# A change to a kernel

A Trainium2 kernel in raw Bass. Each change is traced through the code before it is run; then its result is given, and at the end why.

## The inputs

From the reference program:

~~~python
kernel_name = 'mk_adj_ffn_d1_adj_r2_55d0ba'
~~~

The reference program's inputs, by name, type and shape:

~~~text
x: float32 [4096, 256]
adj: float32 [4096, 4096]
L0_gnn_W: float32 [256, 256]
L0_gnn_b: float32 [256]
L0_ffn_W_fc1: float32 [512, 256]
L0_ffn_b_fc1: float32 [512]
L0_ffn_W_in: float32 [2048, 512]
L0_ffn_conv_w: float32 [1024, 4]
L0_ffn_conv_b: float32 [1024]
L0_ffn_W_xproj: float32 [64, 1024]
L0_ffn_W_dt: float32 [1024, 32]
L0_ffn_b_dt: float32 [1024]
L0_ffn_A_log: float32 [1024, 16]
L0_ffn_D: float32 [1024]
L0_ffn_W_out: float32 [512, 1024]
L0_ffn_W_fc2: float32 [256, 512]
L0_ffn_b_fc2: float32 [256]
~~~

## The kernel

This version passes the check below. Parts that the changes do not touch are left out, as marked.

~~~python
from contextlib import ExitStack
import numpy as np
import concourse.bass as bass
from concourse import mybir
F32 = mybir.dt.float32
ACT = mybir.ActivationFunctionType
ALU = mybir.AluOpType
AX_X = mybir.AxisListType.X
P = 128
N = 4096
C = 256
DM = 512
DI = 1024
NS = 16
R = 32
T = 512
NCH = N // T
TB = T // P
CT = DI // P
G = 4
NG = CT // G
FT = C // P
KT = DM // P
# ... lines 24 to 35 stand in the diff
    def next(self):
        self.n += 1
        return self.base + self.n
    def value(self):
        return self.base + self.n
    def enter(self, k):
        self.start, self.base = self.n, k * self.per
    def leave(self, times):
# ... lines 44 to 57 stand in the diff
CONV_AT = [38, 43, 48, 53, 66, 72, 79, 86]
OUT_LOW_AT = [74, 77, 81, 84]
Z_HIGH_AT = [88, 90, 92, 94]
DBC_AT = [99, 101, 103, 105]
# ... lines 62 to 80 stand in the diff
T_PER = NG * STEPS * TB
def build(nc, t):
    nc.disable_value_cache = True
    ctx = ExitStack()
    with ctx:
        def sb(name, *shape):
            return ctx.enter_context(nc.sbuf_tensor(name, [P, *shape], F32))
        def sem(name):
            return ctx.enter_context(nc.semaphore(name))
# ... lines 90 to 99 left out
        convb = sb("convb", CT)
        bdt = sb("bdt", CT)
        dpar = sb("dpar", CT)
        amat = sb("amat", CT, NS)
        gnn_b = sb("gnn_b", C)
# ... lines 105 to 112 stand in the diff
        mv = sb("mv", TB, 2)
        st = sb("st", TB, 6)
        rstd = sb("rstd", TB)
        xlnT = sb("xlnT", 2 * FT, T)
        xo = sb("xo", 2, TB, C)
        upre = sb("upre", 2, T + 3)
        hist = sb("hist", CT, 3)
        dbc = sb("dbc", T)
        ccol = sb("ccol", NCH * TB, NS)
        bcast = sb("bcast", B_SLOTS, T)
        state = sb("state", NS, CT)
        yT = sb("yT", TB, G * P)
# ... lines 125 to 135 stand in the diff
        wfc1 = big[:, 12288:13312].rearrange("p (m f) -> p m f", m=KT)
        wfc2T = big[:, 13312:14336].rearrange("p (m o) -> p m o", m=KT)
        gnn_w = yT[:, 0, :].rearrange("p (f o) -> p f o", f=FT)
        bfc1 = yT[:, 1, 0:KT]
        rows = big2[:, :].rearrange("p (b n) -> p b n", b=2)
# ... lines 141 to 153 stand in the diff
        act_const = sem("act_const")
        rows_landed = [sem(f"rows_landed{i}") for i in range(2)]
        stat_ready = sem("stat_ready")
        pow_done = sem("pow_done")
        xn_ready = sem("xn_ready")
        xj_landed = [sem(f"xj_landed{i}") for i in range(SETUP_SLOTS)]
        adj0_landed = [sem(f"adj0_landed{i}") for i in range(SETUP_SLOTS)]
        rows_free = sem("rows_free")
        xw_stored = [sem(f"xw_stored{i}") for i in range(SETUP_SLOTS)]
        a_full = sem("a_full")
        a_free = sem("a_free")
        d_full = sem("d_full")
        d_free = sem("d_free")
        t_full = sem("t_full")
# ... lines 168 to 173 stand in the diff
        xo_ready = sem("xo_ready")
        var_ready = sem("var_ready")
        rstd_ready = sem("rstd_ready")
# ... lines 177 to 180 left out
        skip_ready = sem("skip_ready")
        silu_u = sem("silu_u")
# ... lines 183 to 192 left out
        saved = sem("saved")
# ... lines 194 to 212 left out
        def _(sp):
            sp.sem_inc(out_stored, 32)
            for dst, src in CONSTS:
                sp.dma_start(dst, src).then_inc(const_landed, 16)
            sp.wait_ge(pool_const, 2)
            for dst, src in PADDED:
                sp.dma_start(dst, src).then_inc(const_landed, 16)
            with sp.Fori(0, NJ // SETUP_SLOTS) as jp:
                for b in range(SETUP_SLOTS):
# ... lines 222 to 247 stand in the diff
                if not last:
                    sp.wait_ge(silu_u, (k + 1) * CT)
                    load_own(k + 1)
# ... lines 251 to 260 stand in the diff
                        load_b(k, j + B_SLOTS)
                    elif not last:
                        load_b(k + 1, j + B_SLOTS - NG * NS)
# ... lines 264 to 271 stand in the diff
            chunk(0, first=True)
            with sp.Fori(1, NCH - 2) as k:
                chunk(k)
            chunk(NCH - 2, pre=False)
            chunk(NCH - 1, last=True)
            store_out(NCH - 1, last=True)
            sp.wait_ge(out_stored, 16 * (NCH + 2))
        @block.gpsimd
        def _(pool):
# ... lines 281 to 283 left out
            nc.gpsimd.memset(state[:], 0.0).then_inc(pool_const, 1)
# ... lines 285 to 307 left out
            def delta_du(c, i):
                pool.wait_ge(soft_ready, c * CT + i + 1)
                nc.gpsimd.tensor_tensor(delta[:, i, :], delta[:, i, :], du[:, i, :], ALU.add).then_inc(delta_ready, 1)
                pool.wait_ge(delta_ready, c * CT + i + 1)
                nc.gpsimd.tensor_tensor(du[:, i, :], delta[:, i, :], u[:, i, :], ALU.mult).then_inc(du_ready, 1)
            def drive_of(k, g, s, q):
                unit = (g * NS + s) * G + q
                if q == 0:
                    pool.wait_ge(b_landed[s % B_SLOTS], (k * (NG * NS // B_SLOTS) + (g * NS + s) // B_SLOTS + 1) * 16)
                if s == 0:
                    pool.wait_ge(du_ready, (k + 1) * CT + g * G + q + 1)
                pool.wait_ge(scanned, k * UNITS + unit + 1 - DRV_SLOTS + SCAN_FREE)
                nc.gpsimd.tensor_tensor(drive[:, unit % DRV_SLOTS, :], du[:, g * G + q, :], bcast[:, s % B_SLOTS, :],
                                        ALU.mult).then_inc(drive_ready, 1)
            def chunk(k, last=False):
                for g in range(NG):
                    for s in range(NS):
                        for q in range(G):
                            x = (g * STEPS + s + 1) * TB + q
# ... lines 327 to 336 stand in the diff
            for i in range(G):
                delta_du(0, i)
            chunk(0)
            with pool.Fori(1, NCH - 1) as k:
                chunk(k)
            chunk(NCH - 1, last=True)
        @block.scalar
        def _(act):
# ... lines 345 to 360 stand in the diff
            nc.scalar.activation(bin_c[:], src[:, 0:2 * CT], ACT.Copy).then_inc(a_free, 1)
            for i in range(CT):
                src = take()
                nc.scalar.activation(wout_c[:, i, :], src[:, 0:C], ACT.Copy).then_inc(a_free, 1)
            a.per = SETUP_SLOTS * 3
            with act.Fori(0, NJ // SETUP_SLOTS) as jp:
                a.enter(jp)
                for b in range(SETUP_SLOTS):
                    j = jp * SETUP_SLOTS + b
                    src = take()
                    nc.scalar.activation(win_c[:, b % FT, bass.ds((jp * 2 + b // FT) * P, P)], src[:, 0:P], ACT.Copy).then_inc(a_free, 1)
                    src = take()
                    nc.scalar.activation(xnT[:, b, :], src[:, 0:C], ACT.Copy).then_inc(a_free, 1)
# ... lines 374 to 380 stand in the diff
                    act.dma_start(xw_dram[bass.ds(j * P, P), :], xws[:, b, :]).then_inc(xw_stored[b], 16)
                a.leave(NJ // SETUP_SLOTS)
            a.per = A_PER
            for b in range(SETUP_SLOTS):
# ... lines 385 to 394 stand in the diff
                                     ACT.Copy).then_inc(a_free, 1)
            def in_out(k, i):
                src = take()
                act.wait_ge(hist_saved, k * CT + i + 1)
                nc.scalar.activation(upre[:, i % 2, 0:3], hist[:, i, :], ACT.Copy)
                nc.scalar.activation(upre[:, i % 2, 3:T + 3], src[:], ACT.Identity, bias=bin_c[:, i:i + 1]).then_inc(a_free, 1)
                wait_taken()
                nc.scalar.activation(hist[:, i, :], upre[:, i % 2, T:T + 3], ACT.Copy).then_inc(hist_saved, 1)
            def conv_out(i):
                src = take()
                nc.scalar.activation(u[:, i, :], src[:], ACT.Identity, bias=convb[:, i:i + 1]).then_inc(a_free, 1)
            def dbc_out(k):
                src = take()
                act.wait_ge(b_stored, (k + 1) * 16)
                nc.scalar.activation(dbc[:], src[:], ACT.Copy).then_inc(a_free, 1)
                wait_taken()
                act.dma_start(b_dram[bass.ds(k, 1)].rearrange("o s t -> (o s) t"), dbc[R:R + NS, :]).then_inc(b_stored, 16)
# ... lines 412 to 418 left out
            def softplus_terms(i):
# ... lines 420 to 422 left out
                nc.scalar.activation(delta[:, i, :], src[:], ACT.Relu, bias=bdt[:, i:i + 1]).then_inc(a_free, 1)
                act.wait_ge(act_self, v)
                nc.scalar.activation(du[:, i, :], du[:, i, :], ACT.Exp, scale=-1.0).then_inc(act_self, 1)
                act.wait_ge(act_self, me.next())
                nc.scalar.activation(du[:, i, :], du[:, i, :], ACT.Ln, bias=1.0).then_inc(soft_ready, 1)
            def z_out(c):
                src = take()
                nc.scalar.activation(zs[:, c % G, :], src[:], ACT.Identity, bias=bin_c[:, CT + c:CT + c + 1]).then_inc(a_free, 1)
            def exp_tables():
                nc.scalar.preload_act_table_set("natural_log_exp_and_others")
            def silu_of_z():
                for q in range(G):
                    nc.scalar.activation(zs[:, q, :], zs[:, q, :], ACT.Silu).then_inc(silu_z, 1)
            def silu_of_u(half):
                for i in range(half * G, (half + 1) * G):
                    nc.scalar.activation(u[:, i, :], u[:, i, :], ACT.Silu).then_inc(silu_u, 1)
            def skip_term(k, g):
                n = g * STEPS
                act.wait_ge(t_full, k * T_PER + n * TB)
                act.wait_ge(saved, (k + 1) * (NG * NS) + g * NS - 1)
                for q in range(G):
                    nc.scalar.activation(hbuf[:, n % 2, q, :], u[:, g * G + q, :], ACT.Copy,
                                         scale=dpar[:, g * G + q:g * G + q + 1]).then_inc(skip_ready, 1)
            def start_y(k, g, b):
                act.wait_ge(t_full, k * T_PER + g * STEPS * TB + b + 1 + TB)
                nc.scalar.activation(yT[:, b, :], bank_t[b % 2][:], ACT.Copy).then_inc(t_free, 1)
# ... lines 449 to 461 stand in the diff
                        act.wait_ge(drive_ready, k * UNITS + DRIVE_FREE)
                    softplus_terms(G + DT_HIGH_AT.index(y))
                if y in Z_LOW_AT:
                    if y == Z_LOW_AT[0] and not first:
                        act.wait_ge(d_full, k * D_PER + 2 + 1)
# ... lines 467 to 471 left out
                if y in Z_HIGH_AT:
                    if y == Z_HIGH_AT[0]:
                        act.wait_ge(d_full, k * D_PER + (8 if last else 10) + 1)
                    z_out(G + Z_HIGH_AT.index(y))
                if x == SILU_HIGH_AT and last:
                    wait_taken()
                    silu_of_z()
                    exp_tables()
# ... lines 480 to 486 stand in the diff
                    in_out(k + 1, IN_AT.index(y))
                if y - 1 in CONV_AT:
                    if y - 1 == CONV_AT[0]:
                        act.wait_ge(du_ready, (k + 1) * CT + G)
                    if y - 1 == CONV_AT[G]:
                        act.wait_ge(du_ready, (k + 2) * CT)
                        act.wait_ge(skip_ready, (k + 1) * CT)
# ... lines 494 to 506 left out
                    c_out(k + 1)
                if y in DT_LOW_AT:
# ... lines 509 to 515 stand in the diff
                            x = (g * STEPS + r) * TB + q
                            if r:
                                if r == 1:
                                    act.wait_ge(delta_ready, k * CT + g * G + q + 1)
# ... lines 520 to 526 stand in the diff
                            elif not first:
                                save_state(k - 1, NG - 1, NS - 1)
                            act.wait_ge(silu_u, (k + 1) * CT)
# ... lines 530 to 537 stand in the diff
                in_out(0, i)
                conv_out(i)
            wait_taken()
# ... lines 541 to 557 stand in the diff
            a = Tally(A_PER)
# ... lines 559 to 573 stand in the diff
            for c in range(2 * CT):
                for m in range(KT):
                    mm = nc.tensor.matmul(dst[:, c:c + 1], winT[:, m, c * P:(c + 1) * P], bfc1[:, m:m + 1],
                                          start=(m == 0), stop=(m == KT - 1))
            mm.then_inc(a_full, 1)
            for i in range(CT):
                dst = fill_a()
                for m in range(KT):
                    mm = nc.tensor.matmul(dst[:, 0:C], woutM[:, m, i * P:(i + 1) * P], wfc2T[:, m, :],
# ... lines 583 to 589 stand in the diff
                a.enter(jp)
                for b in range(SETUP_SLOTS):
                    j = jp * SETUP_SLOTS + b
                    dst = fill_a()
                    for m in range(KT):
                        mm = nc.tensor.matmul(dst[:, 0:P], wfc1[:, m, (b % FT) * P:(b % FT + 1) * P],
                                              winT[:, m, bass.ds((jp * 2 + b // FT) * P, P)], start=(m == 0), stop=(m == KT - 1))
                    mm.then_inc(a_full, 1)
                    pe.wait_ge(xn_ready, j + 1)
                    dst = fill_a()
                    for f in range(FT):
                        mm = nc.tensor.transpose(dst[:, f * P:(f + 1) * P], xj[:, b, f * P:(f + 1) * P], ident[:])
                    mm.then_inc(a_full, 1)
                    turned = a.value()
                    dst = fill_a()
                    wait_a(turned)
                    for f in range(FT):
                        mm = nc.tensor.matmul(dst[:, 0:C], xnT[:, b, f * P:(f + 1) * P], gnn_w[:, f, :],
                                              start=(f == 0), stop=(f == FT - 1))
                    mm.then_inc(a_full, 1)
# ... lines 610 to 638 stand in the diff
                        c = (2 * h + b) * P
                        mm = nc.tensor.transpose(dst[:, b * C + f * P:b * C + (f + 1) * P], gT[:, f, c:c + P], ident[:])
                mm.then_inc(d_full, 1)
            def xln_turn(k, f):
                pe.wait_ge(xln_ready, (k + 1) * TB)
                dst = fill_a()
                for b in range(TB):
                    mm = nc.tensor.transpose(dst[:, b * P:(b + 1) * P], xin[:, b, f * P:(f + 1) * P], ident[:])
                mm.then_inc(a_full, 1)
            def in_product(k, c):
                dst = fill_a()
                for f in range(FT):
                    mm = nc.tensor.matmul(dst[:], win_c[:, f, c * P:(c + 1) * P],
                                          xlnT[:, bass.ds((k % 2) * FT + f, 1), :].rearrange("p o t -> p (o t)"),
                                          start=(f == 0), stop=(f == FT - 1))
                mm.then_inc(a_full, 1)
            def conv(i, half):
# ... lines 656 to 662 stand in the diff
                    mm.then_inc(a_full, 1)
# ... lines 664 to 670 stand in the diff
                if part == 3:
                    mm.then_inc(a_full, 1)
            def c_turn():
                dst = fill_a()
                wait_a(a.value() - 1)
                for b in range(TB):
                    mm = nc.tensor.transpose(dst[:, b * P:(b + 1) * P], dbc[:, b * P:(b + 1) * P], ident[:])
                mm.then_inc(a_full, 1)
            def dt_product(i):
                dst = fill_a()
                nc.tensor.matmul(dst[:], wdt[:, i * P:(i + 1) * P], dbc[:], start=True, stop=True).then_inc(a_full, 1)
            def turn_h(k, g, r, b):
                n = g * STEPS + r
                if b == 0:
                    if r == 0:
                        pe.wait_ge(skip_ready, k * CT + (g + 1) * G)
                    else:
                        pe.wait_ge(scanned, k * UNITS + (g * NS + r) * G + SCAN_FREE)
                pe.wait_ge(t_free, k * T_PER + n * TB + b + 1)
                for q in range(G):
# ... lines 691 to 697 stand in the diff
                mm.then_inc(d_full, 1)
# ... lines 699 to 707 stand in the diff
                if b % 2:
                    mm.then_inc(d_full, 1)
            def beside(k, x, first, last, pre):
                if x in OUT_AT and not first:
                    out_product(1, OUT_AT.index(x), 0)
                if x in DT_HIGH_AT:
                    dt_product(G + DT_HIGH_AT.index(x))
                if x in Z_LOW_AT:
                    in_product(k, CT + Z_LOW_AT.index(x))
                if x in OUT_LOW_AT:
                    out_product(0, OUT_LOW_AT.index(x), 0)
                if x in Z_HIGH_AT:
                    in_product(k, CT + G + Z_HIGH_AT.index(x))
                if last:
                    return
                for v, at in enumerate(GNN_EARLY):
                    if x == at:
                        gnn_product(k + 1, NLATE + v)
                for v, at in enumerate(GNN_LATE):
                    if x == at and pre:
                        gnn_product(k + 2, v)
                if x in GT_AT:
                    gnn_turn(k + 1, GT_AT.index(x))
                if x in XLN_AT:
                    xln_turn(k + 1, XLN_AT.index(x))
                if x in IN_AT:
                    if x == IN_AT[0]:
                        wait_a(a.value())
                    in_product(k + 1, IN_AT.index(x))
                if x in CONV_AT:
                    conv(CONV_AT.index(x), 0)
                if x - 1 in CONV_AT:
                    conv(CONV_AT.index(x - 1), 1)
                if x in DBC_AT:
                    dbc_product(k + 1, DBC_AT.index(x))
                if x == C_AT:
                    c_turn()
                if x in DT_LOW_AT:
                    dt_product(DT_LOW_AT.index(x))
            def chunk(k, first=False, last=False, pre=True):
                for g in range(NG):
                    kp, gp = (k, 0) if g else (k - 1, 1)
                    for r in range(STEPS):
                        for b in range(TB):
                            if r == 0 and b < len(Y_AT) and (g or not first):
                                for block in Y_AT[b]:
                                    turn_y(kp, gp, block)
                            turn_h(k, g, r, b)
                            beside(k, (g * STEPS + r) * TB + b, first, last, pre)
            filler = iter(range(NLATE))
            def fill(count):
# ... lines 759 to 765 stand in the diff
            after_xln = a.value()
            fill(2)
# ... lines 768 to 796 left out
        def _(dve):
            d = Tally(D_PER)
# ... lines 799 to 807 stand in the diff
            nc.vector.tensor_scalar(amat[:], amat[:], -1.0, None, ALU.mult).then_inc(dve_const, 1)
            dve.wait_ge(const_landed, CONST_ALL)
# ... lines 810 to 814 left out
            with dve.Fori(0, NJ // SETUP_SLOTS) as jp:
                me.enter(jp)
                for b in range(SETUP_SLOTS):
                    j = jp * SETUP_SLOTS + b
                    dve.wait_ge(rows_landed[b % 2], (jp * (SETUP_SLOTS // 2) + b // 2 + 1) * 16)
# ... lines 820 to 823 left out
                    dve.wait_ge(dve_self, me.next())
                    nc.vector.tensor_scalar(stat[:, b, 0:1], stat[:, b, 0:1], 1.0, None, ALU.add)
                    nc.vector.bn_aggr(mv[:, b, :], st[:, b, :]).then_inc(dve_self, 1)
                    dve.wait_ge(dve_self, me.next())
# ... lines 828 to 833 left out
            def x1_part(k, h, part):
                pair = slice(2 * h, 2 * h + 2)
                if part == 0:
                    if h == 0:
                        dve.wait_ge(x_landed, (k + 1) * 32)
                    src = take()
# ... lines 840 to 846 stand in the diff
                        me.next()
                if part == 2:
                    dve.wait_ge(dve_self, me.value())
# ... lines 850 to 852 left out
                if part == 3:
                    dve.wait_ge(dve_self, me.value())
                    for b in range(2 * h, 2 * h + 2):
# ... lines 856 to 859 left out
                        dve.wait_ge(dve_self, me.next())
            def variance():
                last = TB - 1
                nc.vector.tensor_scalar(mv[:, 0:last, 1], mv[:, 0:last, 1], EPS, None, ALU.add)
                nc.vector.bn_aggr(mv[:, last, :], st[:, last, :]).then_inc(dve_self, 1)
                dve.wait_ge(dve_self, me.next())
                nc.vector.tensor_scalar(mv[:, last, 1:2], mv[:, last, 1:2], EPS, None, ALU.add).then_inc(var_ready, 1)
# ... lines 867 to 871 left out
            def scan(k, g, s, q):
                unit = (g * NS + s) * G + q
                n = g * STEPS + s + 1
                if q == 0:
                    dve.wait_ge(t_full, k * T_PER + n * TB)
# ... lines 877 to 888 stand in the diff
                if b == 0:
                    dve.wait_ge(silu_z, k * CT + (g + 1) * G)
                src = take()
                part = zs[:, :, b * P:(b + 1) * P]
                nc.vector.tensor_tensor(part, src[:].rearrange("p (q t) -> p q t", q=G), part, ALU.mult).then_inc(d_free, 1)
            def add_out(k, h):
# ... lines 895 to 899 left out
                nc.vector.tensor_tensor(acc, src[:].rearrange("p (b c) -> p b c", b=2), acc, ALU.add).then_inc(d_free, 1)
            def beside(k, x, first, last):
                for h in range(TB // 2):
                    if x == OUT_AT[2 * h + 1] + 5 and not first:
                        add_out(k - 1, h)
                    if x == OUT_LOW_AT[2 * h + 1] + 5:
                        add_out(k, h)
                if x in X1_AT and not last:
                    i = X1_AT.index(x)
                    if i == 0:
                        dve.wait_ge(xo_ready, (k + 1) * TB)
                    x1_part(k + 1, i // 4, i % 4)
                    if i == len(X1_AT) - 1:
                        variance()
                if x == LN_AT and not last:
                    xln(k + 1)
            def chunk(k, first=False, last=False):
                dve.wait_ge(c_ready, k + 1)
                for g in range(NG):
                    kp, gp = (k, 0) if g else (k - 1, 1)
                    if g or not first:
                        for b in range(TB):
                            add_up(kp, gp, NS, b)
                    for q in range(G):
                        scan(k, g, 0, q)
                        if g or not first:
                            gate(kp, gp, q)
                    for s in range(1, NS):
                        for q in range(G):
                            scan(k, g, s, q)
                            add_up(k, g, s, q)
                            beside(k, (g * STEPS + s + 1) * TB + q, first, last)
# ... lines 932 to 973 left out
~~~

## The check

Each version is built for the chip and then run in the instruction-level simulator with its race detector on. The run must end, and the outputs must be finite and agree with the reference within bounds. A version can fail by a data race, a semaphore race, a deadlock, NaN or inf, wrong values, a read of memory that it has not written, or a refusal by the build. The simulator fills memory that was never written with NaN and refuses most reads of bytes that still belong to an earlier tile. The race detector takes semaphore waits and drains, with what follows from them, as order. Queue order serves between TensorE's matmuls and transposes, except in the row-tile case below; on another engine it does not order a compute instruction's write after an earlier compute instruction's read, whatever the distance. It also counts as data races, when nothing orders them, two engines on one PSUM bank and 32-partition quadrant, reads included; two matmuls from different row tiles of one tiling mode into one bank and quadrant; and two Pool instructions in which different Q7 cores both read or both write the same 16 partitions, the cores being counted from each operand's start partition. A wait on an engine's compute instruction covers its earlier compute instructions. Most reads of SBUF or PSUM bytes last written under another tensor's name are refused, padding included.

## Change 1, to the kernel above

~~~diff
--- before.py
+++ after.py
@@ -24,12 +24,16 @@
 NJ = N // P
 STEPS = NS + 1
 EPS = 1e-5
-ADJ_SLOTS = 4
+HALF = T // 2
+NV = 2 * NJ
+ADJ_SLOTS = 8
 SETUP_SLOTS = 4
-DEC_SLOTS = 4
+DEC_SLOTS = 2
 DRV_SLOTS = 4
 B_SLOTS = 4
-FREE = 2
+A_BANKS = 2
+D_BANKS = 1
+T_BANKS = 2
 class Tally:
     def __init__(self, per=0):
         self.per, self.n, self.base = per, 0, 0
@@ -44,14 +48,16 @@
         assert self.n - self.start == self.per, (self.n - self.start, self.per)
         self.n, self.base = self.start + times * self.per, 0
 UNITS = NG * NS * G
-SCAN_FREE = DEC_SLOTS
+SCAN_FREE = DRV_SLOTS
 DRIVE_FREE = B_SLOTS * G
-ACT_LAG = 9
-Y_AT = [[0, 1], [2], [3]]
+ACT_LAG = 7
+POOL_LAG = 10
+Y_AT = [[0], [1], [2], [3]]
 OUT_AT = [6, 8, 10, 12]
 DT_HIGH_AT = [14, 20, 26, 32]
 GNN_END = 14
-GT_AT = [16, 17]
+GNN_MIDDLE = 86
+GT_AT = [16, 18]
 Z_LOW_AT = [18, 19, 22, 24]
 XLN_AT = [29, 30]
 IN_AT = [34, 40, 45, 50, 62, 69, 75, 82]
@@ -62,19 +68,18 @@
 C_AT = 108
 DT_LOW_AT = [110, 115, 120, 125]
 GNN_EARLY = [0, 1, 2, 3, 4, 5, 7, 9, 11, 13]
-GNN_LATE = list(range(20, 34)) + [36, 42, 47] + list(range(55, 62)) + [95, 96, 97, 98, 100, 102, 104, 106, 107] + \
-    [x for x in range(109, 134) if x not in DT_LOW_AT]
+GNN_LATE = list(range(20, 34)) + [36, 42, 47] + list(range(55, 62)) + [63, 64, 65, 71, 76, 78, 83, 85] + \
+    [95, 96, 97, 98, 100, 102, 104, 106, 107] + [x for x in range(109, 125) if x not in DT_LOW_AT]
 NLATE = len(GNN_LATE)
-assert NLATE % 2 == 0 and NLATE + len(GNN_EARLY) == 2 * NJ, NLATE
+assert NLATE + len(GNN_EARLY) == NV and GNN_LATE[NJ - 1] < GNN_MIDDLE < GNN_LATE[NJ], NLATE
 X1_AT = [21 + i for i in range(TB // 2 * 4)]
 LN_AT = 31
 RSTD_AT = 33
 XO_AT = 8
 SILU_LOW_AT = CONV_AT[3] + 1 + ACT_LAG
 SILU_HIGH_AT = Z_HIGH_AT[-1] + 1 + ACT_LAG
-TILE_AT = GNN_EARLY[0::2] + GNN_LATE[0::2]
-ADJ_BY = [0] + [sum(x <= 4 * j + 12 for x in TILE_AT) for j in range(NG * NS)]
-ADJ_BY[-1] = NJ
+ADJ_BY = [0] + [sum(x <= 4 * j + 12 for x in GNN_EARLY + GNN_LATE) for j in range(NG * NS)]
+ADJ_BY[-1] = NV
 A_PER = 2 + CT + CT + 1 + 1 + CT + CT
 D_GROUP = TB + TB // 2
 D_PER = 2 + NG * D_GROUP
@@ -105,8 +110,9 @@
         fc2_b = sb("fc2_b", C)
         mhalf = sb("mhalf", TB)
         dinv = sb("dinv", NJ)
-        adj_r = sb("adj_r", ADJ_SLOTS, T)
-        xw_r = sb("xw_r", ADJ_SLOTS, C)
+        adj_r = sb("adj_r", ADJ_SLOTS, HALF)
+        adj0 = adj_r[:].rearrange("p (b u) t -> p b (u t)", b=SETUP_SLOTS)
+        gT = sb("gT", FT, T)
         xin = sb("xin", TB, C)
         xwi = sb("xwi", TB, C)
         x1 = sb("x1", TB, C)
@@ -125,11 +131,11 @@
         big = sb("big", 14336)
         u = big[:, 0:4096].rearrange("p (i t) -> p i t", t=T)
         hbuf = big[:, 4096:8192].rearrange("p (b q t) -> p b q t", b=2, t=T)
-        decay = big[:, 8192:10240].rearrange("p (b t) -> p b t", t=T)
+        zs = big[:, 8192:10240].rearrange("p (q t) -> p q t", t=T)
         du = big[:, 10240:14336].rearrange("p (i t) -> p i t", t=T)
         big2 = sb("big2", 8192)
         delta = big2[:, 0:4096].rearrange("p (i t) -> p i t", t=T)
-        zs = big2[:, 4096:6144].rearrange("p (q t) -> p q t", t=T)
+        xw_r = big2[:, 4096:6144].rearrange("p (b c) -> p b c", c=C)
         drive = big2[:, 6144:8192].rearrange("p (b t) -> p b t", t=T)
         winT = big[:, 0:8192].rearrange("p (m e) -> p m e", m=KT)
         woutM = big[:, 8192:12288].rearrange("p (m d) -> p m d", m=KT)
@@ -141,13 +147,14 @@
         xj, xws, xnT = xin, x1, xwi
         stat = sb("stat", SETUP_SLOTS, 2)
         srstd = sb("srstd", SETUP_SLOTS)
-        gT = upre[:, :, 0:T]
         def bank(name):
             return ctx.enter_context(nc.psum_tensor(name, [P, 512], F32))
-        bank_a = [bank(f"bank_a{i}") for i in range(2)]
-        bank_d = [bank(f"bank_d{i}") for i in range(2)]
-        bank_t = [bank(f"bank_t{i}") for i in range(2)]
-        bank_g = [bank(f"bank_g{i}") for i in range(FT)]
+        bank_a = [bank(f"bank_a{i}") for i in range(A_BANKS)]
+        bank_d = [bank(f"bank_d{i}") for i in range(D_BANKS)]
+        bank_t = [bank(f"bank_t{i}") for i in range(T_BANKS)]
+        bank_g = bank("bank_g")
+        decay = [bank(f"decay{i}") for i in range(DEC_SLOTS)]
+        bank_g0 = [bank_g, decay[DEC_SLOTS - 1]]
         const_landed = sem("const_landed")
         pool_const = sem("pool_const")
         dve_const = sem("dve_const")
@@ -168,6 +175,7 @@
         t_free = sem("t_free")
         adj_landed = [sem(f"adj_landed{i}") for i in range(ADJ_SLOTS)]
         adj_free = sem("adj_free")
+        adj0_free = sem("adj0_free")
         g0_closed = sem("g0_closed")
         g_taken = sem("g_taken")
         x_landed = sem("x_landed")
@@ -222,26 +230,28 @@
                     j = jp * SETUP_SLOTS + b
                     sp.wait_ge(rows_free, j + 1)
                     sp.dma_start(rows[:, b % 2, :], t["adj"][bass.ds(j * P, P), :]).then_inc(rows_landed[b % 2], 16)
-                    sp.wait_ge(adj_free, j + 1)
+                    sp.wait_ge(adj0_free, j + 1)
                     sp.dma_start(xj[:, b, :], t["x"][bass.ds(j * P, P), :]).then_inc(xj_landed[b], 16)
-                    sp.dma_start(adj_r[:, b, :], t["adjT"][bass.ds(j * P, P), 0:T]).then_inc(adj0_landed[b], 16)
+                    sp.dma_start(adj0[:, b, :], t["adjT"][bass.ds(j * P, P), 0:T]).then_inc(adj0_landed[b], 16)
             for b in range(SETUP_SLOTS):
                 sp.wait_ge(xw_stored[b], 16 * (NJ // SETUP_SLOTS + 1))
-            sp.wait_ge(adj_free, NJ + ADJ_SLOTS)
+            sp.wait_ge(adj0_free, NJ + SETUP_SLOTS)
             def load_own(c):
                 sp.dma_start(xin[:], t["x"][bass.ds(c * T, T), :].rearrange("(b p) c -> p b c", p=P)).then_inc(x_landed, 16)
                 sp.dma_start(xwi[:], xw_dram[bass.ds(c * T, T), :].rearrange("(b p) c -> p b c", p=P)).then_inc(x_landed, 16)
-            def load_adj(c, j):
-                s = j % ADJ_SLOTS
-                sp.wait_ge(adj_free, c * NJ + j + 1)
-                sp.dma_start(adj_r[:, s, :], t["adjT"][j * P:(j + 1) * P, bass.ds(c * T, T)]).then_inc(adj_landed[s], 16)
+            def load_adj(c, v):
+                h, j = v // NJ, v % NJ
+                s = v % ADJ_SLOTS
+                sp.wait_ge(adj_free, (c - 1) * NV + v + 1)
+                sp.dma_start(adj_r[:, s, :],
+                             t["adjT"][j * P:(j + 1) * P, bass.ds(c * T + h * HALF, HALF)]).then_inc(adj_landed[s], 16)
                 sp.dma_start(xw_r[:, s, :], xw_dram[j * P:(j + 1) * P, :]).then_inc(adj_landed[s], 16)
             def load_b(c, step):
                 sp.wait_ge(drive_ready, c * UNITS + (step + 1 - B_SLOTS) * G + DRIVE_FREE)
                 sp.dma_start(bcast[:, step % B_SLOTS, :],
                              b_dram[bass.ds(c, 1), step % NS, :].partition_broadcast(P)).then_inc(b_landed[step % B_SLOTS], 16)
             def store_out(c, last=False):
-                sp.wait_ge(d_free, (c + 1) * D_PER + (0 if last else 2) + FREE)
+                sp.wait_ge(d_free, (c + 1) * D_PER + (0 if last else 2) + D_BANKS)
                 sp.dma_start(t["out"][bass.ds(c * T, T), :].rearrange("(b p) c -> p b c", p=P),
                              xo[:, bass.ds(c % 2, 1)].rearrange("p o b c -> p (o b) c")).then_inc(out_stored, 16)
             def chunk(k, first=False, last=False, pre=True):
@@ -251,10 +261,10 @@
                 for j in range(NG * NS):
                     if not last:
                         for i in range(ADJ_BY[j], ADJ_BY[j + 1]):
-                            if i < NJ - NLATE // 2:
-                                load_adj(k + 1, NLATE // 2 + i)
+                            if i < NV - NLATE:
+                                load_adj(k + 1, NLATE + i)
                             elif pre:
-                                load_adj(k + 2, i - (NJ - NLATE // 2))
+                                load_adj(k + 2, i - (NV - NLATE))
                         if j == NG * NS - B_SLOTS:
                             sp.wait_ge(b_stored, (k + 3) * 16)
                     if j + B_SLOTS < NG * NS:
@@ -264,8 +274,8 @@
                     if j == 6 and not first:
                         store_out(k - 1)
             load_own(0)
-            for j in range(NLATE // 2):
-                load_adj(1, j)
+            for v in range(NLATE):
+                load_adj(1, v)
             sp.wait_ge(b_stored, 2 * 16)
             for step in range(B_SLOTS):
                 load_b(0, step)
@@ -327,10 +337,10 @@
                             if x == RSTD_AT and not last:
                                 rstd_of(k + 1)
                             drive_of(k, g, s, q)
-                            if x - 1 - ACT_LAG in DT_HIGH_AT:
-                                delta_du(k, G + DT_HIGH_AT.index(x - 1 - ACT_LAG))
-                            if x - 1 - ACT_LAG in DT_LOW_AT and not last:
-                                delta_du(k + 1, DT_LOW_AT.index(x - 1 - ACT_LAG))
+                            if x - POOL_LAG in DT_HIGH_AT:
+                                delta_du(k, G + DT_HIGH_AT.index(x - POOL_LAG))
+                            if x - POOL_LAG in DT_LOW_AT and not last:
+                                delta_du(k + 1, DT_LOW_AT.index(x - POOL_LAG))
                             if x == XO_AT:
                                 start_out(k)
             rstd_of(0)
@@ -345,16 +355,15 @@
             a = Tally(A_PER)
             def take():
                 act.wait_ge(a_full, a.next())
-                return bank_a[(a.n - 1) % 2]
+                return bank_a[(a.n - 1) % A_BANKS]
             def wait_taken():
-                act.wait_ge(a_free, a.value() + FREE)
-            act.sem_inc(a_free, FREE)
+                act.wait_ge(a_free, a.value() + A_BANKS)
+            act.sem_inc(a_free, A_BANKS)
             act.sem_inc(saved, NG * NS)
             act.sem_inc(hist_saved, CT)
             act.sem_inc(b_stored, 16)
             for b in range(SETUP_SLOTS):
                 act.sem_inc(xw_stored[b], 16)
-            act.sem_inc(g_taken, FT)
             act.wait_ge(const_landed, CONST_ALL)
             nc.scalar.activation(amat[:], amat[:], ACT.Exp).then_inc(act_const, 1)
             src = take()
@@ -374,7 +383,7 @@
                     src = take()
                     act.wait_ge(pow_done, j + 1)
                     act.wait_ge(xw_stored[b], (jp + 1) * 16)
-                    act.wait_ge(adj_free, j + 1)
+                    act.wait_ge(adj0_free, j + 1)
                     nc.scalar.activation(xws[:, b, :], src[:, 0:C], ACT.Copy,
                                          scale=dinv[:, bass.ds(j, 1)]).then_inc(a_free, 1)
                     wait_taken()
@@ -385,10 +394,14 @@
                 act.wait_ge(xw_stored[b], 16 * (NJ // SETUP_SLOTS + 1))
             act.wait_ge(dve_const, 1 + 4 * CT)
             me = Tally(2 * CT)
-            def gnn_out(k):
-                act.wait_ge(adj_free, (k + 1) * NJ + ADJ_SLOTS)
+            def gnn_out_first():
+                act.wait_ge(g0_closed, 1)
                 for f in range(FT):
-                    nc.scalar.activation(gT[:, f, :], bank_g[f][:], ACT.Copy).then_inc(g_taken, 1)
+                    nc.scalar.activation(gT[:, f, :], bank_g0[f][:], ACT.Copy).then_inc(g_taken, 1)
+            def gnn_out(k, h):
+                act.wait_ge(adj_free, ADJ_SLOTS + (k - 1) * NV + (h + 1) * NJ)
+                nc.scalar.activation(gT[:, :, h * HALF:(h + 1) * HALF], bank_g[:].rearrange("p (f t) -> p f t", f=FT),
+                                     ACT.Copy).then_inc(g_taken, 1)
             def xln_out(k, f):
                 src = take()
                 nc.scalar.activation(xlnT[:, bass.ds((k % 2) * FT + f, 1), :].rearrange("p o t -> p (o t)"), src[:],
@@ -449,13 +462,13 @@
             def decay_of(k, g, s, q):
                 unit = (g * NS + s) * G + q
                 act.wait_ge(scanned, k * UNITS + unit + 1 - DEC_SLOTS + SCAN_FREE)
-                nc.scalar.activation(decay[:, unit % DEC_SLOTS, :], delta[:, g * G + q, :], ACT.Exp,
+                nc.scalar.activation(decay[unit % DEC_SLOTS][:], delta[:, g * G + q, :], ACT.Exp,
                                      scale=amat[:, g * G + q, s:s + 1]).then_inc(decay_ready, 1)
             def save_state(k, g, s):
                 act.wait_ge(scanned, k * UNITS + (g * NS + s + 1) * G + SCAN_FREE)
                 nc.scalar.activation(state[:, s, g * G:(g + 1) * G], hbuf[:, (g * STEPS + s + 1) % 2, :, T - 1],
                                      ACT.Copy).then_inc(saved, 1)
-            def beside(k, x, first, last):
+            def beside(k, x, first, last, pre):
                 y = x - ACT_LAG
                 if y in DT_HIGH_AT:
                     if y == DT_HIGH_AT[0]:
@@ -480,7 +493,9 @@
                 if last:
                     return
                 if y == GNN_END - 1:
-                    gnn_out(k + 1)
+                    gnn_out(k + 1, 1)
+                if y == GNN_MIDDLE and pre:
+                    gnn_out(k + 2, 0)
                 if y in XLN_AT:
                     xln_out(k + 1, XLN_AT.index(y))
                 if y in IN_AT:
@@ -509,7 +524,7 @@
                     if y == DT_LOW_AT[0]:
                         act.wait_ge(drive_ready, k * UNITS + NS * G + DRIVE_FREE)
                     softplus_terms(DT_LOW_AT.index(y))
-            def chunk(k, first=False, last=False):
+            def chunk(k, first=False, last=False, pre=True):
                 for g in range(NG):
                     for r in range(STEPS):
                         for q in range(G):
@@ -520,7 +535,7 @@
                                 decay_of(k, g, r - 1, q)
                             if r == 2:
                                 start_y(k, g, q)
-                            beside(k, x, first, last)
+                            beside(k, x, first, last, pre)
                         if r == 1:
                             if g:
                                 save_state(k, 0, NS - 1)
@@ -530,8 +545,7 @@
                             skip_term(k, g)
                         if r > 1:
                             save_state(k, g, r - 2)
-            act.wait_ge(g0_closed, 1)
-            gnn_out(0)
+            gnn_out_first()
             for f in range(FT):
                 xln_out(0, f)
             for i in range(CT):
@@ -541,17 +555,19 @@
             for half in range(2):
                 silu_of_u(half)
             exp_tables()
+            gnn_out(1, 0)
             dbc_out(0)
             c_out(0)
             for i in range(G):
                 softplus_terms(i)
             chunk(0, first=True)
-            with act.Fori(1, NCH - 1) as k:
+            with act.Fori(1, NCH - 2) as k:
                 a.enter(k - 1)
                 me.enter(k - 1)
                 chunk(k)
-                a.leave(NCH - 2)
-                me.leave(NCH - 2)
+                a.leave(NCH - 3)
+                me.leave(NCH - 3)
+            chunk(NCH - 2, pre=False)
             chunk(NCH - 1, last=True)
         @block.tensor
         def _(pe):
@@ -559,15 +575,16 @@
             d = Tally(D_PER)
             def fill_a():
                 pe.wait_ge(a_free, a.next())
-                return bank_a[(a.n - 1) % 2]
+                return bank_a[(a.n - 1) % A_BANKS]
             def fill_d():
                 pe.wait_ge(d_free, d.next())
-                return bank_d[(d.n - 1) % 2]
+                return bank_d[(d.n - 1) % D_BANKS]
             def wait_a(use):
-                pe.wait_ge(a_free, use + FREE)
+                pe.wait_ge(a_free, use + A_BANKS)
             pe.sem_inc(d_full, 1)
             pe.sem_inc(t_full, TB)
             pe.sem_inc(adj_free, ADJ_SLOTS)
+            pe.sem_inc(adj0_free, SETUP_SLOTS)
             pe.wait_ge(const_landed, CONST_ALL)
             pe.wait_ge(pool_const, 7)
             dst = fill_a()
@@ -583,7 +600,7 @@
                                           start=(m == 0), stop=(m == KT - 1))
                 mm.then_inc(a_full, 1)
             for f in range(FT):
-                nc.tensor.matmul(bank_g[f][:], state[:].rearrange("p s i -> p (s i)"), winT[:, 0, 0:T], start=True, stop=False,
+                nc.tensor.matmul(bank_g0[f][:], state[:].rearrange("p s i -> p (s i)"), winT[:, 0, 0:T], start=True, stop=False,
                                  skip_group_check=True)
             a.per = SETUP_SLOTS * 3
             with pe.Fori(0, NJ // SETUP_SLOTS) as jp:
@@ -610,29 +627,28 @@
                     wait_a(a.value())
                     pe.wait_ge(adj0_landed[b], (jp + 1) * 16)
                     for f in range(FT):
-                        mm = nc.tensor.matmul(bank_g[f][:], xws[:, b, f * P:(f + 1) * P], adj_r[:, b, :],
+                        mm = nc.tensor.matmul(bank_g0[f][:], xws[:, b, f * P:(f + 1) * P], adj0[:, b, :],
                                               start=False, stop=False, skip_group_check=True)
-                    mm.then_inc(adj_free, 1)
+                    mm.then_inc(adj0_free, 1)
                 a.leave(NJ // SETUP_SLOTS)
             for f in range(FT):
-                mm = nc.tensor.matmul(bank_g[f][:], state[:].rearrange("p s i -> p (s i)"), winT[:, 0, 0:T], start=False,
+                mm = nc.tensor.matmul(bank_g0[f][:], state[:].rearrange("p s i -> p (s i)"), winT[:, 0, 0:T], start=False,
                                       stop=True, skip_group_check=True)
             mm.then_inc(g0_closed, 1)
             a.per = A_PER
             pe.wait_ge(dve_const, 1 + 4 * CT)
             def gnn_product(k, v):
-                j, f = v // FT, v % FT
-                s = j % ADJ_SLOTS
-                if f == 0:
-                    pe.wait_ge(adj_landed[s], ((k - 1) * (NJ // ADJ_SLOTS) + j // ADJ_SLOTS + 1) * 32)
-                    if j == 0:
-                        pe.wait_ge(g_taken, (k + 1) * FT)
-                mm = nc.tensor.matmul(bank_g[f][:], xw_r[:, s, f * P:(f + 1) * P], adj_r[:, s, :],
-                                      start=(j == 0), stop=(j == NJ - 1))
-                if f == FT - 1:
-                    mm.then_inc(adj_free, 1)
-            def gnn_turn(k, h):
-                pe.wait_ge(g_taken, (k + 2) * FT)
+                h, j = v // NJ, v % NJ
+                s = v % ADJ_SLOTS
+                pe.wait_ge(adj_landed[s], ((k - 1) * (NV // ADJ_SLOTS) + v // ADJ_SLOTS + 1) * 32)
+                if j == 0:
+                    pe.wait_ge(g_taken, FT + (k - 1) * 2 + h)
+                for f in range(FT):
+                    mm = nc.tensor.matmul(bank_g[:, f * HALF:(f + 1) * HALF], xw_r[:, s, f * P:(f + 1) * P], adj_r[:, s, :],
+                                          start=(j == 0 and f == 0), stop=(j == NJ - 1), skip_group_check=True)
+                mm.then_inc(adj_free, 1)
+            def gnn_turn(k, h, first_turn=None):
+                pe.wait_ge(g_taken, FT + (k - 1) * 2 + h + 1 if first_turn is None else first_turn)
                 dst = fill_d()
                 for b in range(2):
                     for f in range(FT):
@@ -656,7 +672,7 @@
                 if half == 0:
                     fill_a()
                     wait_a(a.value() - 1)
-                dst = bank_a[(a.n - 1) % 2]
+                dst = bank_a[(a.n - 1) % A_BANKS]
                 for w in (2 * half, 2 * half + 1):
                     mm = nc.tensor.matmul(dst[:], diag[:, i, w, :], upre[:, i % 2, w:w + T], start=(w == 0), stop=(w == 3))
                 if half:
@@ -664,7 +680,7 @@
             def dbc_product(k, part):
                 if part == 0:
                     fill_a()
-                dst = bank_a[(a.n - 1) % 2]
+                dst = bank_a[(a.n - 1) % A_BANKS]
                 for i in (2 * part, 2 * part + 1):
                     pe.wait_ge(silu_u, k * CT + i + 1)
                     mm = nc.tensor.matmul(dst[:], wx[:, i, :], u[:, i, :], start=(i == 0), stop=(i == CT - 1))
@@ -691,7 +707,7 @@
                     mm = nc.tensor.transpose(bank_t[b % 2][:, q * P:(q + 1) * P], hbuf[:, n % 2, q, b * P:(b + 1) * P], ident[:])
                 mm.then_inc(t_full, 1)
             def turn_y(k, g, b):
-                pe.wait_ge(t_free, k * T_PER + ((g + 1) * STEPS - 1) * TB + b + 1 + FREE)
+                pe.wait_ge(t_free, k * T_PER + ((g + 1) * STEPS - 1) * TB + b + 1 + T_BANKS)
                 dst = fill_d()
                 for q in range(G):
                     mm = nc.tensor.transpose(dst[:, q * P:(q + 1) * P], yT[:, b, q * P:(q + 1) * P], ident[:])
@@ -699,9 +715,9 @@
             def out_product(g, b, after):
                 if b % 2 == 0:
                     fill_d()
-                dst = bank_d[(d.n - 1) % 2]
+                dst = bank_d[(d.n - 1) % D_BANKS]
                 gated = d.value() - b // 2 - 1 - (TB - 1 - b) - after
-                pe.wait_ge(d_free, gated + FREE)
+                pe.wait_ge(d_free, gated + D_BANKS)
                 for q in range(G):
                     mm = nc.tensor.matmul(dst[:, (b % 2) * C:(b % 2 + 1) * C], zs[:, q, b * P:(b + 1) * P], wout_c[:, g * G + q, :],
                                           start=(q == 0), stop=(q == G - 1))
@@ -759,7 +775,7 @@
                 for _ in range(count):
                     gnn_product(1, next(filler))
             for h in range(TB // 2):
-                gnn_turn(0, h)
+                gnn_turn(0, h, FT)
             fill(10)
             for f in range(FT):
                 xln_turn(0, f)
@@ -799,9 +815,9 @@
             me = Tally(2 * TB + TB // 2 + TB)
             def take():
                 dve.wait_ge(d_full, d.next() + 1)
-                return bank_d[(d.n - 1) % 2]
-            dve.sem_inc(d_free, FREE)
-            dve.sem_inc(t_free, FREE)
+                return bank_d[(d.n - 1) % D_BANKS]
+            dve.sem_inc(d_free, D_BANKS)
+            dve.sem_inc(t_free, T_BANKS)
             dve.sem_inc(scanned, SCAN_FREE)
             dve.sem_inc(rows_free, 2)
             dve.wait_ge(act_const, 1)
@@ -840,7 +856,7 @@
                     nc.vector.tensor_tensor(x1[:, pair, :], src[:].rearrange("p (b c) -> p b c", b=2), xwi[:, pair, :],
                                             ALU.add).then_inc(d_free, 1)
                 if part == 1:
-                    dve.wait_ge(d_free, d.value() + FREE)
+                    dve.wait_ge(d_free, d.value() + D_BANKS)
                     for b in range(2 * h, 2 * h + 2):
                         nc.vector.scalar_tensor_tensor(x1[:, b, :], x1[:, b, :], dinv[:, bass.ds(k * TB + b, 1)], gnn_b[:],
                                                        ALU.mult, ALU.add).then_inc(dve_self, 1)
@@ -877,12 +893,12 @@
                     dve.wait_ge(saved, (k + 1) * (NG * NS) + g * NS + max(s - 1, 0))
                 dve.wait_ge(decay_ready, k * UNITS + unit + 1)
                 dve.wait_ge(drive_ready, k * UNITS + unit + 1 + DRIVE_FREE)
-                nc.vector.tensor_tensor_scan(hbuf[:, n % 2, q, :], decay[:, unit % DEC_SLOTS, :], drive[:, unit % DRV_SLOTS, :],
+                nc.vector.tensor_tensor_scan(hbuf[:, n % 2, q, :], decay[unit % DEC_SLOTS][:], drive[:, unit % DRV_SLOTS, :],
                                              state[:, s, g * G + q:g * G + q + 1], ALU.mult, ALU.add).then_inc(scanned, 1)
             def add_up(k, g, r, b):
                 use = k * T_PER + (g * STEPS + r) * TB + b
                 dve.wait_ge(t_full, use + 1 + TB)
-                dve.wait_ge(t_free, use + FREE if r == 1 and b == 0 else use - TB + 1 + FREE)
+                dve.wait_ge(t_free, use + T_BANKS if r == 1 and b == 0 else use - TB + 1 + T_BANKS)
                 nc.vector.scalar_tensor_tensor(yT[:, b, :], bank_t[b % 2][:], ccol[:, bass.ds(k * TB + b, 1), r - 1],
                                                yT[:, b, :], ALU.mult, ALU.add).then_inc(t_free, 1)
             def gate(k, g, b):
~~~

### Trace

1. The diff, in its order.
- Constants: `ADJ_SLOTS` 4→8, `DEC_SLOTS` 4→2, `FREE` split into `A_BANKS` 2, `D_BANKS` 1, `T_BANKS` 2; `SCAN_FREE = DRV_SLOTS` (4); lags, `Y_AT`, `GT_AT`, `GNN_LATE`, `ADJ_BY` altered.
- SBUF: `adj_r` reshaped to 8×256, `adj0` view, `gT` its own tensor, `zs` moved into `big`, `xw_r` into `big2`.
- PSUM: `bank_d` one bank, `bank_g` one, `decay` two banks, `bank_g0` borrowing `decay[1]`.
- Semaphores: `adj0_free` added; `g_taken` loses its initial credit.
- Sync: `load_adj` per half tile; credits rebased.
- Pool: `delta_du` at `x - POOL_LAG`.
- Scalar: `gnn_out_first`, `gnn_out(k, h)`, `decay_of` writes PSUM; loop peeled by one chunk.
- Tensor: `gnn_product`, `gnn_turn`, new credits.
- Vector: scan reads `decay` from PSUM; `d_free`/`t_free` credits by bank count.

2. Space. Banks: 2 + 1 + 2 + 1 + 2 = 8, each 512 fp32, so PSUM is exactly full. In SBUF `xw_r` gave up 4×256 words and `gT` takes 2×512 words, so the sum is unchanged. `adj_r` stays 2048 words, and `xw_r` needs 8×256 = 2048, which is what 4096:6144 holds. Space closes.

3. Operand legality. Scalar writes fp32 `decay` to PSUM. The scan has one PSUM tensor, `decay`, and SBUF `drive` and state. The Trainium skill's PSUM page allows at most one PSUM tensor input for a Vector instruction, so this is within the rule.

4. Does the shared `bank_g` lose a half? For `j == 0`, f=0 has `start` true and clears the bank's bits. Then f=1 has `start` false on columns 256:512, finds clear bits and overwrites. Later j accumulate in both halves. The PSUM page's idiom for disjoint columns covers this.

5. Counts. `GNN_LATE` is 14+3+7+8+9+13 = 54, plus 10 early = 64 = `NV`. Index 31 is 85 and index 32 is 95, around 86; the assert holds. A load of tile v waits `adj_free >= (c-1)*64 + v + 1`; with 8 credits that is product v-8 done. Landed counts are 32 per tile, eight uses of each slot per chunk. These agree.

6. Aliases. `zs` lies over `woutM`, last read by setup matmuls whose results Scalar takes before any `z_out`. `xw_r` lies over `rows`, whose statistics precede the last `adj0` matmul, and Sync waits `adj0_free >= NJ + SETUP_SLOTS`. `bank_g0[1]` is `decay[1]`: its read raises `g_taken`, Tensor waits for it before `gnn_turn(0, h, FT)`, and later `a_full` waits on Scalar carry that order to the first decay. No race appears there.

7. Single `bank_d`: does Tensor stick at x=18? `gnn_turn(k+1, 1)` needs `gnn_turn(k+1, 0)` taken by Vector at x=21. Before that Vector's `add_up` at x=21 needs the turn at x=17, issued already. At x=10 the out pair needs `add_out` at x=13, whose `add_up` needs turn 9. Both close.

8. Two decay slots: can Scalar still run far enough ahead? Scalar at r=2 does `decay_of(k, g, r - 1, q)` first and then `start_y(k, g, q)`. Take k=0, g=0. The wait is `scanned >= unit + 1 - DEC_SLOTS + SCAN_FREE`, with initial credit 4:
- q=0, unit 4: value 7, three real scans.
- q=1, unit 5: value 8, four scans.
- q=2, unit 6: value 9, five scans.
- q=3, unit 7: value 10, six scans (units 0 to 5).

Only after that last decay is `start_y(0, 0, 3)` reached.

9. What does Vector do before unit 5? Its chunk runs scans for s=0, q=0..3 (units 0 to 3), then for s=1: `scan(k, g, 1, 0)` (unit 4), `add_up(k, g, 1, 0)`, `beside`, and then `scan(k, g, 1, 1)` (unit 5). So `scanned` stands at 4 + 5 = 9 when `add_up(0, 0, 1, 0)` is reached.

10. What does that `add_up` wait for? `use = 0 + (0 + 1)*4 + 0 = 4`, and with `r == 1 and b == 0` the wait is `t_free >= use + T_BANKS = 6`. The initial `t_free` is 2. Increments come from `start_y` (one for each b) and `add_up`; no `add_up` has yet run. Six therefore needs all four `start_y` calls, the last being `start_y(0, 0, 3)`.

11. Closing the loop: Vector holds at `t_free >= 6` (present value at most 5) until `start_y(0, 0, 3)`. Scalar holds before it at `scanned >= 10` (present value 9) until Vector scans unit 5, which stands behind the `add_up` in Vector's stream. Could the printed order put `start_y` earlier? The context lines read `decay_of(...)`, then `if r == 2: start_y(k, g, q)`, so no. Could credit differ? Vector raises `scanned` by `SCAN_FREE`, which is 4 both before and after. With the old `DEC_SLOTS` of 4, unit 7 waited for 8, four scans, and the loop did not exist.

12. Does another stop come sooner? Scalar's new `gnn_out(1, 0)` waits `adj_free >= 40`, that is 32 products, and Tensor's product 32 waits `g_taken >= 3`. The positions of the fills lie in left-out prologue lines, so this stays undecided; it could only be another hang. The epilogue with one D bank is also left out.

13. Weighing: steps 8 to 11 give a cycle between Scalar and Vector in the first chunk, independent of timing, before any output is stored. Races and arithmetic in the changed places closed. The forecast is a deadlock.

Verdict before the run: it deadlocks (chance of passing: 3 in 100).

### Result

The version deadlocked.

~~~text
DeadlockException: Deadlock detected!
simulate(): machine quiescent with 56 timeline(s) still parked — deadlock:
  core 0 I-15323: parked on SemWait { wait: SyncWait { sync_type: semaphore, id: 127, ant_name: Some("t_free"), wait_mode: sem_ge_imm, wait_value: Some(6), wait_reg: None }, receive_overhead_ns: 7 }
  core 0 I-2491: parked on SemWait { wait: SyncWait { sync_type: semaphore, id: 162, ant_name: Some("scanned"), wait_mode: sem_ge_imm, wait_value: Some(10), wait_reg: None }, receive_overhead_ns: 35 }
  core 0 I-461: parked on SemWait { wait: SyncWait { sync_type: semaphore, id: 161, ant_name: Some("drive_ready"), wait_mode: sem_ge_imm, wait_value: Some(28), wait_reg: None }, receive_overhead_ns: 0 }
  core 0 I-4794: parked on SemWait { wait: SyncWait { sync_type: semaphore, id: 162, ant_name: Some("scanned"), wait_mode: sem_ge_imm, wait_value: Some(10), wait_reg: None }, receive_overhead_ns: 8 }
[cut]
~~~

## Trying a fix

Steps 8 to 11 of the trace found this cycle: the wait for `t_free` 6 is Vector's first `add_up`, and `scanned` 10 is unit 7's decay. The shortened `ACT_LAG` hides a second: `CONV_AT[G]` 66 now reaches Scalar at x=74, where `skip_ready` awaits `skip_term(k, 1)`, issued after x=75.

~~~diff
--- before.py
+++ after.py
@@ -61,6 +61,6 @@
 Z_LOW_AT = [18, 19, 22, 24]
 XLN_AT = [29, 30]
-IN_AT = [34, 40, 45, 50, 62, 69, 75, 82]
-CONV_AT = [38, 43, 48, 53, 66, 72, 79, 86]
+IN_AT = [34, 40, 45, 50, 62, 70, 75, 82]
+CONV_AT = [38, 43, 48, 53, 68, 72, 79, 86]
 OUT_LOW_AT = [74, 77, 81, 84]
 Z_HIGH_AT = [88, 90, 92, 94]
@@ -533,7 +533,7 @@
                                 if r == 1:
                                     act.wait_ge(delta_ready, k * CT + g * G + q + 1)
+                                if r == 2:
+                                    start_y(k, g, q)
                                 decay_of(k, g, r - 1, q)
-                            if r == 2:
-                                start_y(k, g, q)
                             beside(k, x, first, last, pre)
                         if r == 1:
~~~

Before `start_y(0, 0, 3)` Scalar now needs only unit 6's wait, `scanned` 9, which Vector reaches, so `t_free` gets to 6. Convolution 4 is taken at x=76, after `skip_term`. Its halves at 68 and 69 end before the fill at 70, so bank and take order hold. The new risk is convolution 5 at 72 waiting for Scalar's x=77; that closes on units already scanned. Left-out lines and later races keep some doubt. Chance of passing: 77 in 100.

The patched version deadlocked.

~~~text
DeadlockException: Deadlock detected!
simulate(): machine quiescent with 10 timeline(s) still parked — deadlock:
  Core 0: ACT waits for DVE, DVE waits for ACT.
  The program has branches, so an instruction said to be still to come may never run.
  Core 0: ACT is stuck at I-5041 (Activation, kernel.py:465): scanned (Sem162) is 68 and must be >= 69. DVE I-15760 (TensorScalarPtr, kernel.py:896) would add 1, but comes 1 instruction after I-15759, where DVE is stuck; 447 more instructions would add to it.
  Core 0: DVE is stuck at I-15759 (EventSemaphore, just before kernel.py:896): saved (Sem163) is 47 and must be >= 48. ACT I-5046 (Activation, kernel.py:469) would add 1, but comes 3 instructions after I-5041, where ACT is stuck; 111 more instructions would add to it.
[cut]
~~~

### A second try, on top of the first

The first fault is gone: the run passed unit 5 and stopped at the group boundary on another fault that it hid. Convolution 4 at x=76 was not reached. Vector has scanned units 0 to 63, so `scanned` is 68 with its credit of 4. `scan(0, 1, 0, 0)` waits for `saved` 32 + 16 = 48 and finds 47: `save_state(0, 0, 15)` is missing. Scalar issues it after all four decays of r=1, but with `DEC_SLOTS` 2 unit 66 waits for 66 + 1 - 2 + 4 = 69, the very scan being held. Four slots let all four decays pass. The two saves under `if r == 1:` share the slip, the second for each later chunk. The save has to come before the third decay. After the second it adds no wait, since unit 65 already needs unit 63 scanned.

~~~diff
--- before.py
+++ after.py
@@ -536,10 +536,11 @@
                                     start_y(k, g, q)
                                 decay_of(k, g, r - 1, q)
+                                if r == 1 and q == DEC_SLOTS - 1:
+                                    if g:
+                                        save_state(k, 0, NS - 1)
+                                    elif not first:
+                                        save_state(k - 1, NG - 1, NS - 1)
                             beside(k, x, first, last, pre)
                         if r == 1:
-                            if g:
-                                save_state(k, 0, NS - 1)
-                            elif not first:
-                                save_state(k - 1, NG - 1, NS - 1)
                             act.wait_ge(silu_u, (k + 1) * CT)
                             skip_term(k, g)
~~~

After unit 65's decay the save needs only scans through unit 63, which Vector has done, so `saved` reaches 48 and unit 64 runs; unit 66's wait then clears. The number and order of saves stay, and `skip_term` still follows. The gates and turns at the boundary close with two decay slots and one D bank. Still untried are the moved convolution, the later chunks and the left-out epilogue with one D bank, so a further stop or race is possible. Chance of passing: 72 in 100.

The patched version passed the check.

The pass confirms the three orders together; the patched version was not run on a chip. The patch cures the cycles. The moves of convolution 4 and of the input product to 70 rest on the code's count, since no run tested them alone; Tensor does both later. "needs only unit 6's wait" leaves out `start_y`'s own `t_full` wait for 8. By the code, the first cycle could also be mended at `t_free`, by counting Scalar's frees apart.

## Why change 1 failed

The deciding rule comes from the code: a wait placed before an increment in an engine's stream must be met without whatever that increment releases. The Trainium skill's hang-debugging page names unsatisfiable semaphore waits as a usual cause of hangs, so a chip would hang too (not run). Before the change, four decay slots let Scalar finish a whole step of decays on the preceding step's scans alone.

The runs showed the same rule at the group boundary. A save placed after a step's decays may depend only on scans that need no such save, so it must come before the first decay that waits for a scan of the new group.

The lag has a rule of its own. An `ACT_LAG` shortened from 9 to 7 brings every lagged job two places forward, and a job that waits for a `skip_term` in Scalar's own stream has to stay behind it. That one follows from the code, not from a message.

The trace in hindsight. Steps 8 to 11 decided it, and they hold. Step 12 left `gnn_out(1, 0)` undecided because prologue lines are left out; Scalar issues it before chunk 0 and had got past it, so it was no stop. The trace followed the two decay slots through the second step of the first group alone. It did not follow them over the group boundary, where the last save hung next, nor the shorter `ACT_LAG` against `skip_term`. The first two runs stopped in the first chunk and left the epilogue untested. The patched version keeps `D_BANKS` at 1 and completes, so step 7 and the epilogue with one D bank stand in the simulator.

To carry over. When a change cuts the slots between a producer and a consumer, recompute every wait that uses the slot count, at the first units and again at each group boundary, and check whether the consumer's stream holds a wait on something the producer issues only after its last slot. Recheck each job that a changed lag moves against what its own engine must issue first. A counter shared by two engines can demand more increments than the one that is really needed.
